# A change to a kernel

A Trainium2 kernel in raw Bass. Each change is traced through the code before it is run; then its result is given, and at the end why.

## The inputs

From the reference program:

~~~python
kernel_name = 'mk_xattn_ffn_d2_seqx_r8_a6c5c4'
~~~

The reference program's inputs, by name, type and shape:

~~~text
x: float32 [4, 256, 256]
ctx_2048: float32 [4, 256, 256]
itok_BxS_0_1023: int32 [4, 256]
mask_BxSxS2_ff0: float32 [4, 256, 256]
L0_xattn_wq: float32 [256, 256]
L0_xattn_bq: float32 [256]
L0_xattn_wk: float32 [256, 256]
L0_xattn_bk: float32 [256]
L0_xattn_wv: float32 [256, 256]
L0_xattn_bv: float32 [256]
L0_xattn_wo: float32 [256, 256]
L0_xattn_bo: float32 [256]
L0_ffn_Wg: float32 [8, 256, 256]
L0_ffn_Wu: float32 [8, 256, 256]
L0_ffn_Wd: float32 [8, 256, 256]
L0_ffn_Wr: float32 [256, 8]
L0_ffn_temperature: float32 [1]
L1_xattn_W_kvc: float32 [256, 64]
L1_xattn_W_dq: float32 [256, 96]
L1_xattn_W_uq: float32 [96, 2048]
L1_xattn_W_qr: float32 [96, 1024]
L1_xattn_W_uk: float32 [64, 2048]
L1_xattn_W_kr: float32 [64, 64]
L1_xattn_W_uv: float32 [64, 2048]
L1_xattn_W_o: float32 [2048, 256]
L1_ffn_ln1_w: float32 [256]
L1_ffn_ln2_w: float32 [256]
L1_ffn_Wq: float32 [256, 4096]
L1_ffn_Wk: float32 [256, 512]
L1_ffn_Wv: float32 [256, 512]
L1_ffn_Wo: float32 [4096, 256]
L1_ffn_Wr: float32 [256, 32]
L1_ffn_expert_bias: float32 [32]
L1_ffn_Wg: float32 [32, 256, 128]
L1_ffn_Wu: float32 [32, 256, 128]
L1_ffn_Wd: float32 [32, 128, 256]
L1_ffn_Wsg: float32 [256, 128]
L1_ffn_Wsu: float32 [256, 128]
L1_ffn_Wsd: float32 [128, 256]
~~~

## The kernel

This version passes the check below. Parts that the changes do not touch are left out, as marked.

~~~python
import math
from contextlib import ExitStack
import concourse.bass as bass
from concourse import mybir
F32 = mybir.dt.float32
F32R = mybir.dt.float32r
BF16 = mybir.dt.bfloat16
I32 = mybir.dt.int32
ALU = mybir.AluOpType
ACT = mybir.ActivationFunctionType
AX_X = mybir.AxisListType.X
P = 128
B, S, D = 4, 256, 256
TOK = B * S
NT = TOK // P
KD = D // P
# ... lines 17 to 20 left out
        self.nc, self.ctx, self.dram = nc, ctx, dram
        self.stage_ctx, self.stage_sems = ctx, []
    def sb(self, name, shape, dt=F32, ctx=None):
        return (ctx or self.ctx).enter_context(self.nc.sbuf_tensor(name, shape, dt))
    def sem(self, name):
        handle = self.stage_ctx.enter_context(self.nc.semaphore(name))
        self.stage_sems.append(handle)
        return handle
    def stage(self, build, reuse=False):
# ... lines 30 to 47 left out
def tokens(t):
    return slice(t * P, (t + 1) * P)
def wait_from_one(eng, sem, value):
    if value > 0:
        eng.wait_ge(sem, value)
def split3(pe, out, a, b, start, stop):
    (ah, al), (bh, bl) = a, b
    pe.matmul(out, ah, bh, start=start, stop=False, skip_group_check=True)
    pe.matmul(out, ah, bl, start=False, stop=False, skip_group_check=True)
    return pe.matmul(out, al, bh, start=False, stop=stop, skip_group_check=True)
class Group:
    def __init__(self, n, outer, inner):
        self.n, self.outer, self.inner = n, outer, inner
# ... lines 61 to 63 left out
        cur, nxt = Group(n, n // inner, n % inner), Group(n + 1, (n + 1) // inner, (n + 1) % inner)
        step(cur, nxt, edge=nxt.inner == 0, renew=cur.inner == inner - 2 and cur.outer < outer - 1)
    finish(Group(outer * inner - 1, outer - 1, inner - 1))
class Norm:
    def __init__(self, env, tag, mem, rms_weight=None, dst=None):
        self.e, self.tag, self.rms = env, tag, rms_weight
        sb = lambda n, s, d=F32: env.sb(f"{tag}_{n}", s, d, mem)
# ... lines 71 to 79 left out
        self.s_tr, self.s_hi, self.s_lo = s("xT_in_psum"), s("xT_hi_ready"), s("xT_lo_ready")
# ... lines 81 to 113 left out
    def tensor_transpose(self, pe, banks):
        for b in range(B):
            pe.wait_ge(self.s_xn, 2 * b + 2)
            if b >= 2:
                pe.wait_ge(self.s_lo, b - 1)
            bank = banks[b % 2][:].rearrange("p (k t q) -> p k t q", k=KD, t=2)
            for k in range(KD):
                for t in range(2):
                    last = pe.transpose(bank[:, k, t, :], self.xn[:, 2 * b + t, k * P:(k + 1) * P], self.e.ident[:])
            last.then_inc(self.s_tr, 1)
    def scalar_hi(self, act, banks, hi):
        for b in range(B):
            act.wait_ge(self.s_tr, b + 1)
            act.activation(hi[:, :, b * S:(b + 1) * S], banks[b % 2][:].rearrange("p (k q) -> p k q", k=KD),
                           ACT.Copy).then_inc(self.s_hi, 1)
    def vector_lo(self, dve, banks, hi, lo):
        for b in range(B):
            dve.wait_ge(self.s_hi, b + 1)
            cols = slice(b * S, (b + 1) * S)
            dve.tensor_tensor(lo[:, :, cols], banks[b % 2][:].rearrange("p (k q) -> p k q", k=KD),
                              hi[:, :, cols].bitcast(F32), ALU.subtract).then_inc(self.s_lo, 1)
# ... lines 135 to 140 left out
    def __init__(self, env, tag, mem, n, parts=1):
# ... lines 142 to 167 left out
    nc, dram, x = env.nc, env.dram, env.x
    bank = env.bank
    with ExitStack() as mem:
        sb = lambda n, s, d=F32: env.sb(f"qa_{n}", s, d, mem)
        sem = lambda n: env.sem(f"qa_{n}")
# ... lines 173 to 178 left out
        wT = sb("wT", [P, 2, KD, D], BF16)
# ... lines 180 to 207 left out
            s_wTp, s_wT, s_xTp, s_xT = sem("wT_in_psum"), sem("wT_ready"), sem("xqT_in_psum"), sem("xqT_ready")
# ... lines 209 to 396 left out
                def group(n):
                    exps(n)
                    turned(n + 1)
                    probs_turned(n)
# ... lines 401 to 453 left out
                def step(cur, nxt, edge, renew):
                    maxima(nxt.n)
                    parts(nxt.n + 1)
                    outputs(cur.n)
                    turned(nxt.n + 1)
                    probs_turned(nxt.n)
                    store(cur)
                    inverse(nxt.n)
# ... lines 462 to 523 left out
                def step(cur, nxt, edge, renew):
                    scores(nxt)
                    attend(cur.n)
                    turn(nxt.n + 1)
                    turn_probs(nxt.n)
                    turn_back(cur.n)
# ... lines 530 to 575 left out
H1, HD1, RD = 16, 128, 64
QC, KVC = 96, 64
# ... lines 578 to 580 left out
class LatentSetup:
    def __init__(self, env, mem):
        self.e = env
        sb = lambda n, s, d=F32: env.sb(f"la_{n}", s, d, mem)
        sem = lambda n: env.sem(f"la_{n}")
# ... lines 586 to 588 left out
        self.uvT2, self.wo = sb("uvT2", [P, H1, 2 * KVC]), sb("wo", [P, H1, D])
# ... lines 590 to 599 left out
    def sync_load(self, sp):
        for dst, name in self.seg_loads:
            sp.dma_start(dst[:], self.e.dram[name]).then_inc(self.s_seg, 16)
        for dst, name in self.loads:
            sp.dma_start(dst[:], self.e.dram[name]).then_inc(self.s_in, 16)
    def keep(self, mem):
        env = self.e
        sb = lambda n, s, d=F32: env.sb(f"la_{n}", s, d, mem)
        self.keys = sb("keys", [P, NT, FW])
# ... lines 609 to 615 stand in the diff
        sem = lambda n: env.sem(f"la_{n}")
        self.kvcT = sb("kvcT", [KVC, TOK])
# ... lines 618 to 620 left out
        self.exact = [sb(f"exact{i}", [P, 512]) for i in range(2)]
        self.s_kvT, self.s_kvTc, self.s_key, self.s_keyc = (sem(n) for n in (
            "kv_cT_in_psum", "kv_cT_copied", "keys_in_psum", "keys_copied"))
        self.s_turn, self.s_vhi, self.s_vlo = sem("keys_turned"), sem("vals_hi_ready"), sem("vals_lo_ready")
# ... lines 625 to 631 stand in the diff
        if n < 4:
            heads = slice(4 * n, 4 * n + 4)
# ... lines 634 to 642 stand in the diff
            for k in range(KD):
                last = pe.matmul(self.bank(c)[0:KVC, :], self.w_kvc[:, k, :], self.ctxT[:, k, c * 512:(c + 1) * 512],
# ... lines 645 to 653 left out
    def tensor_products(self, pe):
        for n in range(self.PRODUCTS):
# ... lines 656 to 659 left out
            if n < 4:
                for j in range(4):
                    h = 4 * n + j
# ... lines 663 to 672 stand in the diff
        act.wait_ge(self.s_in, self.n_in)
        act.activation(self.qr[:], self.qr[:], ACT.Copy, scale=LA_SCALE).then_inc(self.s_qrs, 1)
        act.wait_ge(self.s_qrs, 1)
        act.activation(self.wa_hi[:, :, KVC:], self.qr[:], ACT.Copy).then_inc(self.s_qrh, 1)
    def scalar_latent(self, act):
        for c in range(2):
            act.wait_ge(self.s_kvT, c + 1)
            act.activation(self.kvcT[:, c * 512:(c + 1) * 512], self.bank(c)[0:KVC, :], ACT.Copy).then_inc(self.s_kvTc, 1)
# ... lines 681 to 687 left out
    def scalar_products(self, act):
        for n in range(self.PRODUCTS):
            src, exact, hi, _, scale = self.product(n)
# ... lines 691 to 732 left out
    def gpsimd_products(self, pool):
        for n in range(self.PRODUCTS):
            _, exact, hi, lo, _ = self.product(n)
# ... lines 736 to 743 left out
I = 128
CH = 512
NC = TOK // CH
RW = 33
def experts(env, tag, layer, latent=None, out=None):
    nc, dram, x = env.nc, env.dram, env.x
    E = 8 if layer == 0 else 32
    UNITS = 16 if layer == 0 else 33
    LOOPS = 7 if layer == 0 else 15
    weights = dram[f"{tag}_weights"]
    WCOLS = 2 * KD * I + D
    with ExitStack() as mem:
        sb = lambda n, s, d=F32: env.sb(f"{tag}_{n}", s, d, mem)
        sem = lambda n: env.sem(f"{tag}_{n}")
        rms_w = sb("rms_w", [P, D]) if layer else None
        norm = Norm(env, tag, mem, rms_w)
        h_hi, h_lo = sb("h_hi", [P, KD, TOK], F32R), sb("h_lo", [P, KD, TOK], F32R)
        wr = sb("wr", [P, KD, P])
# ... lines 762 to 779 stand in the diff
        zero = sb("zero", [P, CH], BF16)
        total, no_expert = sb("total", [P, NT]), sb("no_expert", [P, NT])
        if layer == 0:
            dist, zone, rank = (sb(n, [P, NT, E]) for n in ("dist", "zone", "rank"))
            in_zone_w, fallback = sb("in_zone_w", [P, NT, E]), sb("fallback", [P, NT, E])
# ... lines 785 to 804 stand in the diff
        if latent is not None:
# ... lines 806 to 808 left out
        def _(sp):
            sp.dma_start(wr[:], dram[f"{tag}_wr"]).then_inc(s_const, 16)
            sp.dma_start(rt_bias[:], dram[f"{tag}_route"]).then_inc(s_const, 16)
            if layer:
                sp.dma_start(rms_w[:], dram["ln2_rows"]).then_inc(s_const, 16)
            else:
# ... lines 815 to 830 stand in the diff
                    sp.dma_start(out[:, 2 * g:2 * g + 2, :], x[:, 2 * g:2 * g + 2, :]).then_inc(s_out, 16)
                sp.wait_ge(s_out, 16 * (NT // 2))
        n_const = 48
        @block.gpsimd
        def _(pool):
# ... lines 836 to 839 left out
            pool.tensor_tensor(wr_lo[:], wr[:], wr_hi[:].bitcast(F32), ALU.subtract).then_inc(s_wr, 1)
            def lo_half(u, j, it):
                pool.wait_ge(s_hi, u + 1)
                if it is not None:
                    pool.wait_ge(s_down, 4 * it + 2 * j + 2)
# ... lines 845 to 857 left out
        def _(act):
# ... lines 859 to 861 left out
            act.activation(wr_hi[:], wr[:], ACT.Copy).then_inc(s_wr, 1)
            def hi_half(u, j, it, n):
                act.wait_ge(s_stage[j], 16 * n)
                if it is not None:
                    act.wait_ge(s_down, 4 * it + 2 * j + 2)
                act.activation(w_hi[j][:], stage[j][:], ACT.Copy).then_inc(s_hi, 1)
            if latent is not None:
                latent.scalar_weights(act)
# ... lines 870 to 881 stand in the diff
                act.wait_ge(s_dist, 1)
                act.activation(in_zone_w[:], dist[:], ACT.Exp, scale=-1.0 / 0.1).then_inc(s_ex, 1)
                act.activation(fallback[:], dist[:], ACT.Exp, scale=-1.0 / 0.3).then_inc(s_ex, 1)
# ... lines 885 to 897 stand in the diff
        @block.vector
        def _(dve):
# ... lines 900 to 906 stand in the diff
            taken = [0]
            def link(ins):
                taken[0] += 1
                ins.then_inc(s_step, 1)
                dve.wait_ge(s_step, taken[0])
            if latent is not None:
                latent.vector_bias(dve)
            row = lambda v, n: v.unsqueeze(2).broadcast_to([P, NT, n])
            if layer == 0:
                inh, e8 = score[:, :, 0:E], [P, NT, E, E]
                by_j = lambda v: v.unsqueeze(2).broadcast_to(e8)
                by_e = lambda v: v.unsqueeze(3).broadcast_to(e8)
# ... lines 919 to 925 stand in the diff
                link(dve.scalar_tensor_tensor(dist[:], dist[:], -1.0, dist[:], ALU.mult, ALU.max))
                dve.tensor_scalar(zone[:], inh, GOLDEN_LOWER, None, ALU.is_ge).then_inc(s_dist, 1)
# ... lines 928 to 947 left out
                link(dve.tensor_tensor(in_zone_w[:], in_zone_w[:], fallback[:], ALU.add))
                link(dve.tensor_reduce(total[:], in_zone_w[:], AX_X, ALU.add))
# ... lines 950 to 956 stand in the diff
                                       ALU.add))
                for t in range(NT):
                    dve.max(best[:, t, :], wrest[:, t, 0:E]).then_inc(s_z, 1)
# ... lines 960 to 964 left out
                link(dve.tensor_tensor(wrest[:, :, 0:E], wrest[:, :, 0:E], wfull[:, :, 0:E], ALU.not_equal))
# ... lines 966 to 995 stand in the diff
            run_units(dve, unit, None, LOOPS, UNITS)
            if layer:
                dve.wait_ge(s_twice, 1)
            for g in range(NT // 2):
                dve.wait_ge(s_down, NC * UNITS - 1 + g // (NT // 2 // NC))
                dve.tensor_tensor(x[:, 2 * g:2 * g + 2, :], Y[g][:].rearrange("p (t d) -> p t d", t=2),
                                  x[:, 2 * g:2 * g + 2, :], ALU.add).then_inc(s_add, 1)
            dve.wait_ge(s_add, NT // 2)
        @block.tensor
# ... lines 1005 to 1011 stand in the diff
            for c in range(NC):
# ... lines 1013 to 1024 stand in the diff
# ... lines 1025 to 1028 left out
            def gate_up_part(u, c, j, n):
                cols = slice(c * CH, (c + 1) * CH)
# ... lines 1031 to 1051 stand in the diff
                    t = c * (CH // P) + q
                    last = split3(pe, Y[t // 2][:, (t % 2) * D:(t % 2 + 1) * D],
# ... lines 1054 to 1089 stand in the diff
    for it in range(0, loops):
# ... lines 1091 to 1102 left out
HG = 4
NG = H1 // HG
def latent_attention(env, setup):
    nc, x = env.nc, env.x
    keys, vals, bias, key_cos, key_sin = setup.keys, setup.vals, setup.bias, setup.key_cos, setup.key_sin
    wa_hi, wa_lo, c_hi, c_lo, w_dq = setup.wa_hi, setup.wa_lo, setup.c_hi, setup.c_lo, setup.w_dq
    with ExitStack() as mem:
        sb = lambda n, s, d=F32: env.sb(f"la_{n}", s, d, mem)
        sem = lambda n: env.sem(f"la_{n}")
        bank = env.bank
# ... lines 1113 to 1120 left out
        s_s, s_max, s_exp, s_inv, s_prob = (sem(n) for n in (
# ... lines 1122 to 1127 stand in the diff
            sb = lambda n, s, d=F32: env.sb(f"la_{n}", s, d, prep)
            norm = Norm(env, "la", prep)
            w_dq_hi, w_dq_lo = sb("w_dq_hi", [P, KD, P], F32R), sb("w_dq_lo", [P, KD, P], F32R)
            h_hi, h_lo = sb("h_hi", [P, KD, TOK], F32R), sb("h_lo", [P, KD, TOK], F32R)
# ... lines 1132 to 1134 left out
            def _(pool):
                pool.wait_ge(s_wdq, 1)
                pool.tensor_tensor(w_dq_lo[:], w_dq[:], w_dq_hi[:].bitcast(F32), ALU.subtract).then_inc(s_wdq, 1)
# ... lines 1138 to 1149 left out
            def _(dve):
                norm.vector_normalise(dve)
                norm.vector_lo(dve, bank[0:2], h_hi, h_lo)
                for n in range(2):
                    dve.wait_ge(s_kTh, n + 1)
                    cols = slice(n * 512, (n + 1) * 512)
                    dve.tensor_tensor(kT_lo[:, cols], bank[4 + n][:], kT_hi[:, cols].bitcast(F32),
                                      ALU.subtract).then_inc(s_kTl, 1)
                for c in range(2):
                    dve.wait_ge(s_qch, c + 1)
                    cols = slice(c * 512, (c + 1) * 512)
# ... lines 1161 to 1164 left out
            def _(pe):
# ... lines 1166 to 1171 left out
                for c in range(2):
                    pe.wait_ge(norm.s_lo, 2 * c + 2)
                    cols = slice(c * 512, (c + 1) * 512)
# ... lines 1175 to 1180 left out
        sb = lambda n, s, d=F32: env.sb(f"la_{n}", s, d, mem)
# ... lines 1182 to 1184 left out
        rot_a, rot_b = sb("rot_a", [P, 2, HG, RD]), sb("rot_b", [P, 2, HG, RD])
        qT_hi, qT_lo = sb("qT_hi", [P, 2, HG, P], F32R), sb("qT_lo", [P, 2, HG, P], F32R)
# ... lines 1187 to 1215 stand in the diff
                for t in range(2):
                    act.wait_ge(s_q, 2 * n + t + 1)
                    act.activation(q[:, t], bank[t][:].rearrange("p (h f) -> p h f", h=HG), ACT.Copy).then_inc(s_qc, 1)
            def q_high(n):
                for t in range(2):
                    act.wait_ge(s_qT, 2 * n + t + 1)
                    act.activation(qT_hi[:, t], heads(bank[t]), ACT.Copy).then_inc(s_qTh, 1)
# ... lines 1223 to 1231 left out
                    act.activation(pT_view(pT_hi, u), pT_bank(u), ACT.Copy).then_inc(s_pTh, 1)
# ... lines 1233 to 1239 stand in the diff
                exps(0)
            def step(cur, nxt, edge, renew):
                q_copies(nxt.n)
                pT_high(cur.n)
                q_high(nxt.n)
                outputs_high(cur.n)
                exps(nxt.n)
# ... lines 1247 to 1251 left out
        def _(dve):
# ... lines 1253 to 1286 left out
            def pT_low(n):
                for u in range(4):
# ... lines 1289 to 1299 stand in the diff
                dve.tensor_tensor(rows2, Y[:].rearrange("p (t d) -> p t d", t=2), rows2, ALU.add).then_inc(s_add, 1)
# ... lines 1301 to 1306 left out
            def step(cur, nxt, edge, renew):
# ... lines 1308 to 1314 stand in the diff
                    value_slot(nxt.n, nxt.outer)
                maxima(nxt.n)
# ... lines 1317 to 1323 stand in the diff
        @block.tensor
        def _(pe):
# ... lines 1326 to 1338 left out
            def scores(g):
                cols = bass.ts(g.outer, S)
# ... lines 1341 to 1347 stand in the diff
                        out = bank[4 + u][:, j * S:(j + 1) * S]
                        split3(pe, out, (qT_hi[:, t, h, :], qT_lo[:, t, h, :]), (kT_hi[:, cols], kT_lo[:, cols]),
# ... lines 1350 to 1372 left out
                    last.then_inc(s_o, 1)
# ... lines 1374 to 1384 stand in the diff
                turn_q(0)
                scores(first)
            def step(cur, nxt, edge, renew):
                project(nxt)
                turn_probs(cur.n)
                turn_q(nxt.n)
                attend(cur)
                scores(nxt)
                output(cur)
# ... lines 1394 to 1398 left out
NKV, REP, HD = 4, 8, 128
QKV = (REP + 2) * HD
NR = REP + 1
TURNS = [(), (0, 1), (2, 3), (4, 5), (6,), (7,)]
def grouped_attention(env):
    nc, dram, x = env.nc, env.dram, env.x
    SCALE = 1.0 / math.sqrt(HD)
    half = HD // 2
    bank = env.bank
    with ExitStack() as mem:
        sb = lambda n, s, d=F32: env.sb(f"ga_{n}", s, d, mem)
        sem = lambda n: env.sem(f"ga_{n}")
        h_hi, h_lo = sb("h_hi", [P, KD, TOK + S], F32R), sb("h_lo", [P, KD, TOK + S], F32R)
# ... lines 1412 to 1414 left out
        w_hi, w_lo = sb("w_hi", [P, KD, QKV], F32R), sb("w_lo", [P, KD, QKV], F32R)
        wo_hi, wo_lo = sb("wo_hi", [P, REP, D], F32R), sb("wo_lo", [P, REP, D], F32R)
        s_const, s_stage, s_stwo = sem("constants_loaded"), sem("w_loaded"), sem("wo_loaded")
# ... lines 1418 to 1479 left out
        oT_hi, oT_lo = sb("oT_hi", [P, REP, S], F32R), sb("oT_lo", [P, REP, S], F32R)
# ... lines 1481 to 1488 left out
        s_o, s_oh, s_ol = sem("oT_in_psum"), sem("oT_hi_ready"), sem("oT_lo_ready")
        s_y, s_add = sem("y_in_psum"), sem("residual_added")
        TILE_COLS = ((0, slice(0, P)), (1, slice(P, P + S)))
        Y = bank[7]
# ... lines 1493 to 1508 left out
            def normalise(n):
                for h in range(REP):
                    pool.wait_ge(s_inv, REP * n + h + 1)
                    for t, cols in TILE_COLS:
                        pool.tensor_tensor(prob[:, h, cols], prob[:, h, cols],
                                           rinv[:, h, t:t + 1].broadcast_to([P, cols.stop - cols.start]),
                                           ALU.mult).then_inc(s_prob, 1)
# ... lines 1516 to 1523 left out
            def step(cur, nxt, edge, renew):
                rotate(nxt.n)
                if renew:
                    w_low(pool, nxt.outer + 1)
                normalise(nxt.n)
                if edge:
                    wo_low(nxt.outer)
# ... lines 1531 to 1587 left out
            def step(cur, nxt, edge, renew):
                for m in range(2 * NCH):
                    project(nxt.n, m)
                    for h in TURNS[m]:
                        pT_copy(cur.n, h)
                outputs(cur.n)
                if renew:
                    act.wait_ge(s_q, 2 * NCH * nxt.n + 2 * NCH)
                    w_high(act, nxt.outer + 1)
                scored(nxt.n, nxt.inner)
                if edge:
                    wo_high(nxt.outer)
# ... lines 1600 to 1622 left out
            def outputs_low(n, pairs):
                for p in pairs:
                    dve.wait_ge(s_oh, 4 * n + p + 1)
                    dve.tensor_tensor(oT_lo[:, 2 * p:2 * p + 2, :], bank[p][:].rearrange("p (h n) -> p h n", h=2),
                                      oT_hi[:, 2 * p:2 * p + 2, :].bitcast(F32), ALU.subtract).then_inc(s_ol, 1)
# ... lines 1628 to 1673 left out
            def step(cur, nxt, edge, renew):
                pT_low(cur.n, range(0, 4))
                rope(nxt.n, (0,))
                pT_low(cur.n, range(4, REP))
                outputs_low(cur.n, (0, 1))
                rope(nxt.n, (1,))
                outputs_low(cur.n, (2, 3))
                def between():
                    residual(cur.n, cur.inner)
                    keep_values(nxt.n)
                scored(nxt.n, between)
# ... lines 1685 to 1777 left out
            def step(cur, nxt, edge, renew):
                for m in range(2 * NCH):
                    project(nxt, m)
                    for h in TURNS[m]:
                        turn_probs(cur.n, h)
                attend(cur.n, lambda p: p < 2 and pe.wait_ge(s_qc, 2 * NCH * nxt.n + 2 * NCH - 1 + p))
                pe.wait_ge(s_wolo, cur.outer + 1)
                output(cur.n, 0)
                output(cur.n, 1)
                scored(nxt.n, lambda i: output(cur.n, i))
# ... lines 1788 to 1797 left out
        env = Env(nc, ctx, dram)
        env.x = env.sb("x", [P, NT, D])
        env.ident, env.ident_bf = env.sb("ident", [P, P]), env.sb("ident_bf", [P, P], BF16)
        env.minus_half = env.sb("minus_half", [P, NT])
        env.bank = [ctx.enter_context(nc.psum_tensor(f"bank{i}", [P, 512], F32)) for i in range(8)]
        env.s_x, env.s_const = env.sem("x_loaded"), env.sem("identities_loaded")
# ... lines 1804 to 1820 left out
        env.x_in = env.sb("x_in", [P, NT, D])
# ... lines 1822 to 1826 left out
def layout(i):
    import numpy as np
    bf = mybir.dt.np(BF16)
# ... lines 1830 to 1848 left out
    d["f0_route"] = c(np.broadcast_to(i["L0_ffn_temperature"], (P, 32)))
# ... lines 1850 to 1859 stand in the diff
    d["mask"] = tok(i["mask_BxSxS2_ff0"])
    d["ctxT"] = c(i["ctx_2048"].reshape(TOK, KD, P).transpose(2, 1, 0))
    d["w_kvc"] = c(kmaj(i["L1_xattn_W_kvc"]))
    d["w_dq"] = np.zeros((P, KD, P), np.float32)
    d["w_dq"][:, :, :QC] = kmaj(i["L1_xattn_W_dq"])
# ... lines 1865 to 1871 stand in the diff
    d["la_cos"], d["la_sin"] = rotary(RD)
    d["seg"] = c(i["itok_BxS_0_1023"].reshape(NT, P).T)
# ... lines 1874 to 1888 left out
        np.concatenate([a, b], axis=1).astype(np.float32).reshape(S // P, P, width).transpose(1, 0, 2))
    cos, sin = np.cos(ang.astype(np.float64)), np.sin(ang.astype(np.float64))
    return lay(cos, cos), lay(-sin, sin)
def kernel(**inputs):
# ... lines 1893 to 1897 left out
    dram = {k[3:]: nc.dram_tensor(k, v.shape, mybir.dt.from_np(v.dtype), kind="ExternalInput").ap()
# ... lines 1899 to 1904 left out
~~~

## The check

Each version is built for the chip and then run in the instruction-level simulator with its race detector on. The run must end, and the outputs must be finite and agree with the reference within bounds. A version can fail by a data race, a semaphore race, a deadlock, NaN or inf, wrong values, a read of memory that it has not written, or a refusal by the build. The simulator fills memory that was never written with NaN and refuses most reads of bytes that still belong to an earlier tile.

## Change 1, to the kernel above

~~~diff
--- before.py
+++ after.py
@@ -609,7 +609,7 @@
         self.bias = sb("bias", [P, NT, S], BF16)
         self.vals = sb("vals", [P, NT, 2, KVC], F32R)
         self.wa_hi, self.wa_lo = sb("wa_hi", [QC, H1, FW], F32R), sb("wa_lo", [QC, H1, FW], F32R)
-        self.c_hi, self.c_lo = sb("c_hi", [P, H1, D], F32R), sb("c_lo", [P, H1, D], F32R)
+        self.c_hi, self.c_lo = sb("c_hi", [P, H1 // 2, D], F32R), sb("c_lo", [P, H1 // 2, D], F32R)
     def begin(self, mem):
         env = self.e
         sb = lambda n, s, d=F32: env.sb(f"la_{n}", s, d, mem)
@@ -625,7 +625,7 @@
         self.s_qrs, self.s_qrh, self.s_qrl = sem("qr_scaled"), sem("qr_hi_ready"), sem("qr_lo_ready")
         self.s_p, self.s_pe, self.s_ph, self.s_pl = (sem(n) for n in (
             "product_in_psum", "product_copied", "product_hi_ready", "product_lo_ready"))
-    PRODUCTS = 12
+    PRODUCTS = 8
     def bank(self, n):
         return self.e.bank[n % 4]
     def product(self, n):
@@ -634,9 +634,9 @@
             view = lambda v: v[0:QC, 0:4 * KVC].rearrange("p (h c) -> p h c", h=4)
             return view(self.bank(n)[:]), view(self.exact[n % 2][:]), self.wa_hi[:, heads, 0:KVC], \
                 self.wa_lo[:, heads, 0:KVC], LA_SCALE
-        heads = slice(2 * n - 8, 2 * n - 6)
+        pairs = slice(2 * n - 8, 2 * n - 6)
         view = lambda v: v.rearrange("p (h d) -> p h d", h=2)
-        return view(self.bank(n)[:]), view(self.exact[n % 2][:]), self.c_hi[:, heads, :], self.c_lo[:, heads, :], 1.0
+        return view(self.bank(n)[:]), view(self.exact[n % 2][:]), self.c_hi[:, pairs, :], self.c_lo[:, pairs, :], 1.0
     def tensor_latent(self, pe):
         pe.wait_ge(self.s_in, self.n_in)
         for c in range(2):
@@ -663,10 +663,10 @@
                     last = pe.matmul(self.bank(n)[0:QC, j * KVC:(j + 1) * KVC], self.uqT[:, h, :], self.ukT[:, h, :],
                                      start=True, stop=True)
             else:
-                for j in range(2):
-                    h = 2 * n - 8 + j
-                    last = pe.matmul(self.bank(n)[:, j * D:(j + 1) * D], self.uvT2[:, h, :], self.wo[:, h, :],
-                                     start=True, stop=True)
+                for j in range(4):
+                    h = 4 * n - 16 + j
+                    last = pe.matmul(self.bank(n)[:, j // 2 * D:(j // 2 + 1) * D], self.uvT2[:, h, :], self.wo[:, h, :],
+                                     start=j % 2 == 0, stop=j % 2 == 1)
             last.then_inc(self.s_p, 1)
         pe.wait_ge(self.s_ph, self.PRODUCTS)
     def scalar_weights(self, act):
@@ -762,18 +762,17 @@
         wr_hi, wr_lo = sb("wr_hi", [P, KD, P], F32R), sb("wr_lo", [P, KD, P], F32R)
         rt_bias = sb("rt_bias", [P, 32])
         logitT = sb("logitT", [32, TOK])
-        NS = 8 if layer == 0 else RW
-        sel = sb("sel", [3 * RW, NS * P], BF16)
         score = sb("score", [P, NT, 32])
         wfull = sb("wfull", [P, NT, RW])
-        wpart = sb("wpart", [P, NT, 3, RW], BF16)
         wrest = sb("wrest", [P, NT, RW])
-        wT = sb("wT", [3 * RW, TOK], BF16)
+        wT = sb("wT", [RW, TOK])
+        w_dram = nc.dram_tensor(f"{tag}_w_rows", (RW, TOK), F32, kind="Internal").ap()
+        wb = [sb(f"wb{j}", [P, TOK]) for j in range(2)]
         stage = [sb(f"stage{j}", [P, WCOLS]) for j in range(2)]
         w_hi = [sb(f"w_hi{j}", [P, WCOLS], F32R) for j in range(2)]
         w_lo = [sb(f"w_lo{j}", [P, WCOLS], F32R) for j in range(2)]
         sg = sb("silu_gate", [P, CH])
-        gu = sb("gate_up", [P, CH])
+        sgw = sb("silu_weighted", [P, CH])
         act_f = sb("act_f", [P, CH])
         act_hi = [sb(f"act_hi{c}", [P, CH], F32R) for c in range(NC)]
         act_lo = [sb(f"act_lo{c}", [P, CH], F32R) for c in range(NC)]
@@ -785,20 +784,24 @@
             pairs, before = sb("pairs", [P, NT, E, E]), sb("before", [P, E, E])
         else:
             best = sb("best", [P, NT, 8])
-        s_sel, s_out = sem("selector_loaded"), sem("result_stored")
+        s_out = sem("result_stored")
+        s_wd, s_wbl = sem("w_rows_stored"), [sem(f"w_rows_loaded{j}") for j in range(2)]
         s_const, s_wr, s_stage = sem("const_loaded"), sem("wr_split"), [sem(f"stage_loaded{j}") for j in range(2)]
         s_lg, s_lgc, s_lgt = sem("logitsT_in_psum"), sem("logitsT_copied"), sem("logits_in_psum")
         s_sc, s_step, s_z = sem("scores_ready"), sem("route_step"), sem("logits_scaled")
         s_dist, s_ex = sem("distance_ready"), sem("route_exps_ready")
-        s_wpart, s_wTp, s_wT = sem("w_parts_ready"), sem("wT_in_psum"), sem("wT_ready")
+        s_weights, s_wTp, s_wT = sem("row_weights_ready"), sem("wT_in_psum"), sem("wT_ready")
         s_hi, s_lo = sem("unit_hi_ready"), sem("unit_lo_ready")
-        s_gate, s_up, s_wb = sem("gate_in_psum"), sem("up_in_psum"), sem("w_rows_in_psum")
-        s_sg, s_gu, s_act = sem("silu_ready"), sem("gate_up_ready"), sem("act_ready")
+        s_gate, s_up = sem("gate_in_psum"), sem("up_in_psum")
+        s_sg, s_sgw, s_act = sem("silu_ready"), sem("silu_weighted_ready"), sem("act_ready")
         s_ahi, s_alo = sem("act_hi_ready"), sem("act_lo_ready")
         s_down, s_zero, s_zd = sem("down_done"), sem("zero_ready"), sem("y_zeroed")
         s_add, s_twice = sem("residual_added"), sem("input_added_again")
         Y = env.bank[0:4]
-        GATE, UP, WB, X7 = env.bank[4:8]
+        GATE, UP = env.bank[4:8:2], env.bank[5:8:2]
+        FREE = [GATE[1], UP[1]]
+        PER = 2 if layer == 0 else 1
+        ROWS = UNITS // PER
         gate_w = lambda w, k: w[:, k * I:(k + 1) * I]
         up_w = lambda w, k: w[:, (KD + k) * I:(KD + k + 1) * I]
         down_w = lambda w: w[:, 2 * KD * I:]
@@ -815,16 +818,26 @@
                 sp.dma_start(before[:], dram["before"]).then_inc(s_const, 16)
             for j in range(2):
                 sp.dma_start(stage[j][:], weights[j]).then_inc(s_stage[j], 16)
-            sp.dma_start(sel[:], dram["sel"][:, 0:NS * P]).then_inc(s_sel, 16)
-            def load(u, j, it):
-                sp.wait_ge(s_hi, 2 * it + j + 1)
-                sp.wait_ge(s_lo, 2 * it + j + 1)
-                sp.dma_start(stage[j][:], weights[u]).then_inc(s_stage[j], 16)
-            for it in range(0, (UNITS - 2) // 2):
-                for j in range(2):
-                    load(2 * it + 2 + j, j, it)
-            if UNITS % 2:
-                load(UNITS - 1, 0, (UNITS - 3) // 2)
+            def load(u):
+                sp.wait_ge(s_hi, u - 1)
+                sp.wait_ge(s_lo, u - 1)
+                sp.dma_start(stage[u % 2][:], weights[u]).then_inc(s_stage[u % 2], 16)
+            def load_rows(r):
+                if r >= 2:
+                    sp.wait_ge(s_act, NC * PER * (r - 1))
+                sp.dma_start(wb[r % 2][:], w_dram[r:r + 1, :].broadcast_to([P, TOK])).then_inc(s_wbl[r % 2], 16)
+            for u in (2, 3):
+                load(u)
+            sp.wait_ge(s_wT, 2)
+            sp.dma_start(w_dram, wT[:]).then_inc(s_wd, 16)
+            sp.wait_ge(s_wd, 16)
+            for r in range(2):
+                load_rows(r)
+            for u in range(UNITS):
+                if u + 4 < UNITS:
+                    load(u + 4)
+                if u % PER == PER - 1 and u // PER + 2 < ROWS:
+                    load_rows(u // PER + 2)
             if out is not None:
                 for g in range(NT // 2):
                     sp.wait_ge(s_add, g + 1)
@@ -870,12 +883,12 @@
                 latent.scalar_latent(act)
             for j in range(2):
                 hi_half(j, j, None, 1)
-            norm.scalar_hi(act, [GATE, UP], h_hi)
+            norm.scalar_hi(act, [GATE[0], UP[0]], h_hi)
             if latent is not None:
                 latent.scalar_keys(act)
             for c in range(NC):
                 act.wait_ge(s_lg, c + 1)
-                act.activation(logitT[:, c * CH:(c + 1) * CH], [WB, X7][c][0:32, :], ACT.Copy).then_inc(s_lgc, 1)
+                act.activation(logitT[:, c * CH:(c + 1) * CH], FREE[c][0:32, :], ACT.Copy).then_inc(s_lgc, 1)
             if layer == 0:
                 act.wait_ge(s_z, 1)
                 act.activation(score[:, :, 0:E], score[:, :, 0:E], ACT.Sigmoid).then_inc(s_sc, 1)
@@ -885,13 +898,13 @@
                 latent.scalar_products(act)
             else:
                 act.wait_ge(s_lgt, 1)
-                act.activation(score[:], WB[:, 0:NT * 32].rearrange("p (t e) -> p t e", e=32),
+                act.activation(score[:], FREE[0][:, 0:NT * 32].rearrange("p (t e) -> p t e", e=32),
                                ACT.Sigmoid).then_inc(s_sc, 1)
             def unit(n):
                 n, c = n
                 act.wait_ge(s_gate, n + 1)
-                wait_from_one(act, s_gu, n)
-                act.activation(sg[:], GATE[:], ACT.Silu).then_inc(s_sg, 1)
+                wait_from_one(act, s_sgw, n)
+                act.activation(sg[:], GATE[c][:], ACT.Silu).then_inc(s_sg, 1)
                 act.wait_ge(s_act, n + 1)
                 act.activation(act_hi[c][:], act_f[:], ACT.Copy).then_inc(s_ahi, 1)
             run_units(act, unit, hi_half, LOOPS, UNITS)
@@ -900,7 +913,7 @@
             if layer:
                 dve.wait_ge(s_const, n_const)
             norm.vector_normalise(dve)
-            norm.vector_lo(dve, [GATE, UP], h_hi, h_lo)
+            norm.vector_lo(dve, [GATE[0], UP[0]], h_hi, h_lo)
             dve.memset(zero[:], 0.0).then_inc(s_zero, 1)
             if layer:
                 dve.tensor_tensor(x[:], x[:], env.x_in[:], ALU.add).then_inc(s_twice, 1)
@@ -919,7 +932,7 @@
                 dve.wait_ge(s_const, n_const)
                 link(dve.reciprocal(total[:, 0:1], rt_bias[:, 0:1]))
                 dve.wait_ge(s_lgt, 1)
-                dve.tensor_scalar(inh, WB[:, 0:NT * 32].rearrange("p (t e) -> p t e", e=32)[:, :, 0:E],
+                dve.tensor_scalar(inh, FREE[0][:, 0:NT * 32].rearrange("p (t e) -> p t e", e=32)[:, :, 0:E],
                                   total[:, 0:1], None, ALU.mult).then_inc(s_z, 1)
                 dve.wait_ge(s_sc, 1)
                 link(dve.tensor_scalar(dist[:], inh, GOLDEN_CENTER, None, ALU.subtract))
@@ -950,7 +963,7 @@
                 link(dve.tensor_scalar(total[:], total[:], 1e-8, None, ALU.max))
                 link(dve.reciprocal(total[:], total[:]))
                 link(dve.memset(wfull[:], 0.0))
-                link(dve.tensor_tensor(wfull[:, :, 0:E], in_zone_w[:], row(total[:], E), ALU.mult))
+                dve.tensor_tensor(wfull[:, :, 0:E], in_zone_w[:], row(total[:], E), ALU.mult).then_inc(s_weights, 1)
             else:
                 dve.wait_ge(s_sc, 1)
                 link(dve.tensor_tensor(wrest[:, :, 0:E], score[:], rt_bias[:].unsqueeze(1).broadcast_to([P, NT, E]),
@@ -966,30 +979,20 @@
                 link(dve.tensor_tensor(score[:], score[:], wrest[:, :, 0:E], ALU.mult))
                 link(dve.tensor_reduce(total[:], score[:], AX_X, ALU.add))
                 link(dve.reciprocal(total[:], total[:]))
-                link(dve.tensor_tensor(wfull[:, :, 0:E], score[:], row(total[:], E), ALU.mult))
                 link(dve.memset(wfull[:, :, E:E + 1], 1.0))
-            steps = [0]
-            def step(ins):
-                steps[0] += 1
-                ins.then_inc(s_wpart, 1)
-                dve.wait_ge(s_wpart, steps[0])
-            step(dve.tensor_copy(wpart[:, :, 0, :], wfull[:]))
-            step(dve.tensor_tensor(wrest[:], wfull[:], wpart[:, :, 0, :], ALU.subtract))
-            step(dve.tensor_copy(wpart[:, :, 1, :], wrest[:]))
-            step(dve.tensor_tensor(wfull[:], wrest[:], wpart[:, :, 1, :], ALU.subtract))
-            step(dve.tensor_copy(wpart[:, :, 2, :], wfull[:]))
+                dve.tensor_tensor(wfull[:, :, 0:E], score[:], row(total[:], E), ALU.mult).then_inc(s_weights, 1)
             for h in range(2):
                 dve.wait_ge(s_wTp, h + 1)
-                dve.tensor_copy(wT[:, h * CH:(h + 1) * CH],
-                                [WB, X7][h][:].bitcast(BF16)[0:3 * RW, 0:CH]).then_inc(s_wT, 1)
+                dve.tensor_copy(wT[:, h * CH:(h + 1) * CH], FREE[h][0:RW, :]).then_inc(s_wT, 1)
             def unit(n):
                 n, c = n
+                r = n // (NC * PER)
+                dve.wait_ge(s_wbl[r % 2], 16 * (r // 2) + 16)
+                dve.wait_ge(s_sg, n + 1)
+                dve.tensor_tensor(sgw[:], wb[r % 2][:, c * CH:(c + 1) * CH], sg[:], ALU.mult).then_inc(s_sgw, 1)
                 dve.wait_ge(s_up, n + 1)
-                dve.wait_ge(s_sg, n + 1)
-                dve.tensor_tensor(gu[:], UP[:], sg[:], ALU.mult).then_inc(s_gu, 1)
-                dve.wait_ge(s_wb, n + 1)
-                dve.wait_ge(s_gu, n + 1)
-                dve.tensor_tensor(act_f[:], WB[:], gu[:], ALU.mult).then_inc(s_act, 1)
+                dve.wait_ge(s_sgw, n + 1)
+                dve.tensor_tensor(act_f[:], UP[c][:], sgw[:], ALU.mult).then_inc(s_act, 1)
                 dve.wait_ge(s_ahi, n + 1)
                 dve.tensor_tensor(act_lo[c][:], act_f[:], act_hi[c][:].bitcast(F32),
                                   ALU.subtract).then_inc(s_alo, 1)
@@ -1005,7 +1008,7 @@
         def _(pe):
             if latent is not None:
                 latent.tensor_latent(pe)
-            norm.tensor_transpose(pe, [GATE, UP])
+            norm.tensor_transpose(pe, [GATE[0], UP[0]])
             if latent is not None:
                 latent.tensor_keys(pe)
             pe.wait_ge(s_wr, 2)
@@ -1013,12 +1016,12 @@
                 pe.wait_ge(norm.s_lo, 2 * c + 2)
                 cols = slice(c * CH, (c + 1) * CH)
                 for k in range(KD):
-                    last = split3(pe, [WB, X7][c][:], (wr_hi[:, k, :], wr_lo[:, k, :]),
+                    last = split3(pe, FREE[c][:], (wr_hi[:, k, :], wr_lo[:, k, :]),
                                   (h_hi[:, k, cols], h_lo[:, k, cols]), k == 0, k == KD - 1)
                 last.then_inc(s_lg, 1)
             pe.wait_ge(s_lgc, 2)
             for t in range(NT):
-                last = pe.transpose(WB[:, t * 32:(t + 1) * 32], logitT[:, tokens(t)], env.ident[0:32, 0:32])
+                last = pe.transpose(FREE[0][:, t * 32:(t + 1) * 32], logitT[:, tokens(t)], env.ident[0:32, 0:32])
             last.then_inc(s_lgt, 1)
             if latent is not None:
                 latent.tensor_products(pe)
@@ -1031,21 +1034,14 @@
                 h = [(h_hi[:, k, cols], h_lo[:, k, cols]) for k in range(KD)]
                 if c == 0:
                     pe.wait_ge(s_lo, u + 1)
-                wait_from_one(pe, s_sg, n)
+                wait_from_one(pe, s_sg, n - 1)
                 for k in range(KD):
-                    last = split3(pe, GATE[:], (gate_w(w_hi[j], k), gate_w(w_lo[j], k)), h[k], k == 0, k == KD - 1)
+                    last = split3(pe, GATE[c][:], (gate_w(w_hi[j], k), gate_w(w_lo[j], k)), h[k], k == 0, k == KD - 1)
                 last.then_inc(s_gate, 1)
-                wait_from_one(pe, s_gu, n)
+                wait_from_one(pe, s_act, n - 1)
                 for k in range(KD):
-                    last = split3(pe, UP[:], (up_w(w_hi[j], k), up_w(w_lo[j], k)), h[k], k == 0, k == KD - 1)
+                    last = split3(pe, UP[c][:], (up_w(w_hi[j], k), up_w(w_lo[j], k)), h[k], k == 0, k == KD - 1)
                 last.then_inc(s_up, 1)
-            def weight_rows(c, n, e):
-                cols = slice(c * CH, (c + 1) * CH)
-                wait_from_one(pe, s_act, n)
-                pe.matmul(WB[:], sel[:, bass.ds(e * P, P)], wT[:, cols], start=True, stop=True).then_inc(s_wb, 1)
-            def up_part(u, c, j, n, e):
-                gate_up_part(u, c, j, n)
-                weight_rows(c, n, e)
             def down_part(c, j, n):
                 pe.wait_ge(s_alo, n + 1)
                 for q in range(CH // P):
@@ -1054,36 +1050,23 @@
                                   (act_hi[c][:, tokens(q)], act_lo[c][:, tokens(q)]),
                                   (down_w(w_hi[j]), down_w(w_lo[j])), False, False)
                 last.then_inc(s_down, 1)
-            of = (lambda it, j: it) if layer == 0 else (lambda it, j: 2 * it + j)
             pe.wait_ge(norm.s_lo, B)
             gate_up_part(0, 0, 0, 0)
-            pe.wait_ge(s_wpart, 5)
+            pe.wait_ge(s_weights, 1)
             pe.wait_ge(s_lgc, 2)
+            pe.wait_ge(s_sc, 1)
             for h in range(2):
                 for q in range(4):
                     t = 4 * h + q
-                    last = pe.transpose([WB, X7][h][:].bitcast(BF16)[0:3 * RW, q * P:(q + 1) * P],
-                                        wpart[:, t, :, :].rearrange("p a e -> p (a e)"), env.ident_bf[:])
+                    last = pe.transpose(FREE[h][0:RW, q * P:(q + 1) * P], wfull[:, t, :], env.ident[:])
                 last.then_inc(s_wTp, 1)
             pe.wait_ge(s_wT, 2)
-            pe.wait_ge(s_sc, 1)
-            pe.wait_ge(s_sel, 16)
-            weight_rows(0, 0, 0)
-            for it in range(0, LOOPS):
-                for j in range(2):
-                    u = 2 * it + j
-                    up_part(u, 1, j, 2 * u + 1, of(it, j))
-                    down_part(0, j, 2 * u)
-                    nxt = (of(it, 1) if j == 0 else of(it + 1, 0))
-                    up_part(u + 1, 0, 1 - j, 2 * u + 2, nxt)
-                    down_part(1, j, 2 * u + 1)
-            for u in range(2 * LOOPS, UNITS):
+            for u in range(UNITS):
                 j = u % 2
-                e = u // 2 if layer == 0 else u
-                up_part(u, 1, j, 2 * u + 1, e)
+                gate_up_part(u, 1, j, 2 * u + 1)
                 down_part(0, j, 2 * u)
                 if u + 1 < UNITS:
-                    up_part(u + 1, 0, 1 - j, 2 * u + 2, (u + 1) // 2 if layer == 0 else u + 1)
+                    gate_up_part(u + 1, 0, 1 - j, 2 * u + 2)
                 down_part(1, j, 2 * u + 1)
 def run_units(eng, unit, refill, loops, units):
     unit((0, 0))
@@ -1122,6 +1105,7 @@
             "scores_in_psum", "max_ready", "exp_ready", "row_inverse_ready", "prob_ready"))
         s_pT, s_pTh, s_pTl = sem("pT_in_psum"), sem("pT_hi_ready"), sem("pT_lo_ready")
         s_o, s_oh, s_ol = sem("oT_in_psum"), sem("oT_hi_ready"), sem("oT_lo_ready")
+        s_olow, s_oT = sem("low_part_copied"), sem("parts_summed")
         s_y, s_add = sem("y_in_psum"), sem("residual_added")
         half = RD // 2
         with ExitStack() as prep:
@@ -1187,29 +1171,39 @@
         prob = sb("prob", [P, 4, 2, S])
         nmax, rsum, rinv = sb("nmax", [P, 4, 2]), sb("rsum", [P, 4, 2]), sb("rinv", [P, 4, 2])
         pT_hi, pT_lo = sb("pT_hi", [P, 2, HG, S], F32R), sb("pT_lo", [P, 2, HG, S], F32R)
-        oT_hi, oT_lo = sb("oT_hi", [P, HG, S], F32R), sb("oT_lo", [P, HG, S], F32R)
+        o_low = sb("o_low", [P, 2, 2 * S])
+        oT = sb("oT", [P, 2, S])
+        oT_hi, oT_lo = sb("oT_hi", [P, 2, S], F32R), sb("oT_lo", [P, 2, S], F32R)
         block = mem.enter_context(nc.Block())
         TURNED = (bank[3], bank[4], bank[5], bank[2])
         Y = bank[2]
         pT_bank = lambda u: TURNED[u][:].rearrange("p (k j n) -> p k j n", k=2, j=2)
         heads = lambda tile: tile[:].rearrange("p (h n) -> p h n", h=HG)
-        oT_bank = lambda p: bank[6 + p][:].rearrange("p (h n) -> p h n", h=2)
         def pT_view(t, u):
             h, p = u // 2, u % 2
             return t[:, :, 2 * p:2 * p + 2, h * P:(h + 1) * P]
         @block.gpsimd
         def _(pool):
-            def group(n):
+            def rope_sum(n):
                 for t in range(2):
                     pool.wait_ge(s_rot, 6 * n + 3 * t + 3)
                     pool.tensor_tensor(q[:, t, :, KVC:], rot_a[:, t], rot_b[:, t], ALU.add).then_inc(s_roped, 1)
+            def normalise(n):
                 for u in range(4):
                     pool.wait_ge(s_inv, 4 * n + u + 1)
                     pool.tensor_tensor(prob[:, u], prob[:, u], rinv[:, u, :].unsqueeze(2).broadcast_to([P, 2, S]),
                                        ALU.mult).then_inc(s_prob, 1)
-            group(0)
+            def outputs_low(n):
+                for p in range(2):
+                    pool.wait_ge(s_oh, 2 * n + p + 1)
+                    pool.tensor_tensor(oT_lo[:, p], oT[:, p], oT_hi[:, p].bitcast(F32), ALU.subtract).then_inc(s_ol, 1)
+            rope_sum(0)
+            normalise(0)
             for n in range(0, B * NG - 1):
-                group(n + 1)
+                rope_sum(n + 1)
+                outputs_low(n)
+                normalise(n + 1)
+            outputs_low(B * NG - 1)
         @block.scalar
         def _(act):
             def q_copies(n):
@@ -1233,7 +1227,10 @@
             def outputs_high(n):
                 for p in range(2):
                     act.wait_ge(s_o, 2 * n + p + 1)
-                    act.activation(oT_hi[:, 2 * p:2 * p + 2, :], oT_bank(p), ACT.Copy).then_inc(s_oh, 1)
+                    act.activation(o_low[KVC:, p], bank[6 + p][KVC:, :], ACT.Copy).then_inc(s_olow, 1)
+                for p in range(2):
+                    act.wait_ge(s_oT, 4 * n + 2 * p + 2)
+                    act.activation(oT_hi[:, p], oT[:, p], ACT.Copy).then_inc(s_oh, 1)
             def begin(first):
                 q_copies(0)
                 q_high(0)
@@ -1289,11 +1286,15 @@
                     dve.wait_ge(s_pTh, 4 * n + u + 1)
                     dve.tensor_tensor(pT_view(pT_lo, u), pT_bank(u), pT_view(pT_hi, u).bitcast(F32),
                                       ALU.subtract).then_inc(s_pTl, 1)
-            def outputs_low(n):
+            def outputs_summed(n):
                 for p in range(2):
-                    dve.wait_ge(s_oh, 2 * n + p + 1)
-                    dve.tensor_tensor(oT_lo[:, 2 * p:2 * p + 2, :], oT_bank(p), oT_hi[:, 2 * p:2 * p + 2, :].bitcast(F32),
-                                      ALU.subtract).then_inc(s_ol, 1)
+                    dve.wait_ge(s_olow, 2 * n + p + 1)
+                    if p == 0:
+                        wait_from_one(dve, s_ol, 2 * n)
+                    for j in range(2):
+                        cols = slice(j * S, (j + 1) * S)
+                        dve.tensor_tensor(oT[j * KVC:(j + 1) * KVC, p], bank[6 + p][0:KVC, cols], o_low[KVC:, p, cols],
+                                          ALU.add).then_inc(s_oT, 1)
             def residual(n, b):
                 dve.wait_ge(s_y, n + 1)
                 rows2 = x[:, bass.ds(2 * b, 2), :]
@@ -1308,7 +1309,7 @@
                 rotate(nxt.n)
                 pT_low(cur.n)
                 q_low(nxt.n)
-                outputs_low(cur.n)
+                outputs_summed(cur.n)
                 if renew:
                     query_slot(nxt.n + 1, nxt.outer + 1)
                 if edge:
@@ -1317,7 +1318,7 @@
                 residual(cur.n, cur.outer)
             def finish(last):
                 pT_low(last.n)
-                outputs_low(last.n)
+                outputs_summed(last.n)
                 residual(last.n, last.outer)
             pipelined(dve, B, NG, begin, step, finish)
             dve.wait_ge(s_add, B * NG + 1)
@@ -1341,7 +1342,7 @@
                 for u in range(4):
                     t, p = u // 2, u % 2
                     if u == 2:
-                        wait_from_one(pe, s_ol, 2 * g.n)
+                        wait_from_one(pe, s_oT, 4 * g.n)
                     pe.wait_ge(s_qTl, 2 * g.n + t + 1)
                     for j in range(2):
                         h = 2 * p + j
@@ -1374,11 +1375,10 @@
             def output(g):
                 pe.wait_ge(s_ol, 2 * g.n + 2)
                 for t in range(2):
-                    for h in range(HG):
-                        head = bass.ds(g.inner * HG * D + h * D, D)
-                        last = split3(pe, Y[:, t * D:(t + 1) * D], (oT_hi[:, h, tokens(t)], oT_lo[:, h, tokens(t)]),
-                                      (c_hi[:].rearrange("p h d -> p (h d)")[:, head],
-                                       c_lo[:].rearrange("p h d -> p (h d)")[:, head]), h == 0, h == HG - 1)
+                    for p in range(2):
+                        pair = g.inner * 2 + p
+                        last = split3(pe, Y[:, t * D:(t + 1) * D], (oT_hi[:, p, tokens(t)], oT_lo[:, p, tokens(t)]),
+                                      (c_hi[:, pair, :], c_lo[:, pair, :]), p == 0, p == 1)
                 last.then_inc(s_y, 1)
             def begin(first):
                 project(first)
@@ -1850,10 +1850,6 @@
     d["f1_route"] = c(rows(i["L1_ffn_expert_bias"]))
     d["ln2_rows"] = c(rows(i["L1_ffn_ln2_w"]))
     d["before"] = c(rows(np.tril(np.ones((8, 8), np.float32), -1)))
-    sel = np.zeros((3, RW, RW, P), np.float32)
-    for e in range(RW):
-        sel[:, e, e, :] = 1
-    d["sel"] = sel.reshape(3 * RW, RW * P).astype(bf)
     d["wq_wo"] = c(np.concatenate([i[f"L0_xattn_w{n}"].reshape(2, P, D) for n in "qo"]).transpose(1, 0, 2))
     d["wkvT"] = c(np.concatenate([kmaj(i[f"L0_xattn_w{n}"].T) for n in "kv"], axis=2))
     d["l0_bias"] = c(rows(np.stack([i[f"L0_xattn_b{n}"] for n in "qkvo"])))
@@ -1865,7 +1861,9 @@
     d["uqT"] = c(i["L1_xattn_W_uq"].reshape(QC, H1, HD1).transpose(2, 1, 0))
     d["ukT"] = c(i["L1_xattn_W_uk"].reshape(KVC, H1, HD1).transpose(2, 1, 0))
     uvT = i["L1_xattn_W_uv"].reshape(KVC, H1, HD1).transpose(2, 1, 0)
-    d["uvT2"] = c(np.concatenate([uvT, uvT], axis=2))
+    uvT2 = np.zeros((HD1, H1, 2 * KVC), np.float32)
+    uvT2[:, 0::2, 0:KVC], uvT2[:, 1::2, KVC:] = uvT[:, 0::2], uvT[:, 1::2]
+    d["uvT2"] = uvT2
     d["la_wo"] = c(i["L1_xattn_W_o"].reshape(H1, HD1, D).transpose(1, 0, 2))
     d["qr"] = c(i["L1_xattn_W_qr"].reshape(QC, H1, RD))
     d["key_w"] = c(np.concatenate([np.eye(KVC, dtype=np.float32), i["L1_xattn_W_kr"]], axis=1))
~~~

### Trace

1. Hunks in order.
- `keep`: `c_hi`, `c_lo` go from 16 to 8 slots of [P, D].
- `PRODUCTS` 12 to 8; `product` slices `pairs`.
- `tensor_products`: four matmuls per product, two per half bank.
- `experts` buffers: `sel`, `wpart`, `gu` go; `wT` becomes fp32 [33, 1024]; DRAM `w_dram`, `wb[0..1]` and `sgw` come.
- Semaphores: `s_wd`, `s_wbl`, `s_weights`, `s_sgw` come; `s_sel`, `s_wpart`, `s_wb`, `s_gu` go.
- Banks: `GATE` = 4, 6; `UP` = 5, 7; `FREE` = 6, 7.
- Sync queue: new load order, row store, row broadcasts.
- ACT, DVE and PE unit loops use bank `c`; the selector matmul goes.
- `latent_attention`: `o_low`, `oT`, `s_olow`, `s_oT`; the low half moves to gpsimd; `output` contracts head pairs.
- `layout`: `sel` goes, `uvT2` is interleaved with zeros.

2. Products. For n=4, `pairs` is 0:2 and `h = 4 * n - 16 + j` is 0..3; n=5 gives 2:4 and 4..7; n=7 gives 6:8 and 12..15. All 8 pairs and 16 heads are covered. Even heads fill `uvT2` columns 0:64, odd heads 64:128, so j=0 and j=1 add into one [128, 256] area, each contributing zero to the other's rows. Does the start at j=2 spoil columns 0:256? It clears bits over the whole bank, as the Trainium skill's PSUM page says, but not data, and j=1 has already closed the first pair. Clean.

3. Bank map. Old WB and X7 were banks 6 and 7; `FREE` is the same pair, and `[GATE[0], UP[0]]` is the old 4 and 5. `gate_up_part(0, 0, 0, 0)` fills 4 and 5 only, so the row transposes into 6 and 7 do not meet it. Could a transpose into bank 6 overtake the logits read there? `pe.wait_ge(s_sc, 1)` now stands before it; in layer 1 that is the read itself, in layer 0 ACT waited `s_z` from the DVE read. Closed.

4. Row weights. In layer 0 the memset of `wfull` is linked, then the last product increments `s_weights`. In layer 1 column 32 is memset with a link, then columns 0:32 are written with the increment. At `s_weights` 1 all 33 columns are complete. The transpose input [128, 33] with fp32 `ident` gives [33, 128]; four per bank fill 512 fp32 columns, exactly 2 KiB. DVE copies `FREE[h][0:RW, :]` into `wT`; both halves give `s_wT` 2, which holds PE off banks 6 and 7 before n=1.

5. DRAM trip. Is the store ordered with the broadcasts? `sp.wait_ge(s_wT, 2)`, store, `sp.wait_ge(s_wd, 16)`, then `load_rows(0)`. The full 16 means that all data landed, by the Trainium skill's DMA page. All 33 rows are written; a repeated source is allowed there.

6. Reuse of `wb`. Row r+2 waits `s_act` at `NC * PER * (r - 1)` for its own index. Layer 1, r=2: 2, both parts of unit 0. Layer 0, r=2: 4, units 0 and 1. r=7 in layer 0: 24, n=0..23, rows 0..5, so row 5 has been consumed. DVE reads `wb` in the sgw product before `act_f` of that n, and waits `s_sgw` between them. The DVE wait is 16 for rows 0 and 1, 32 for rows 2 and 3; two loads of one parity are never in flight together, so no foreign increment can satisfy it.

7. Sync deadlock? `load(2)` and `load(3)` need hi and lo of units 0 and 1, made before the units; neither depends on `s_wT`. At loop u, `load(u + 4)` needs `s_hi` u+3, thus the refill of unit u+2, which waits `s_down` 2u+2. That needs n up to 2u+1, and if the refill stands after the next unit part in queue order, also row of unit u+1. Layer 1, u=0: rows 0 and 1 are loaded; u=1: row 2 was issued at u=0; in general up to u+1. Layer 0, u=3: unit 4 needs row 2, issued at u=1. The last layer 1 load is 32 at u=28, last row 32 at u=30. The body of `run_units` is left out, but a refill of u+2 must precede n=2u+4, the first user, so row u+1 is the most it can require. No cycle.

8. Stage buffers. `load(u)` waits both halves of unit u-2 through `u - 1`, so `stage[u % 2]` is free and its previous arrival was already waited for.

9. Gate and up banks. PE n waits `s_sg` n-1, silu of n-2, the last user of `GATE[c]`; `s_act` n-1 is the last read of `UP[c]`. n=2: 1 and 1; n=31: 30 and 30. `sg` is overwritten after `s_sgw` n, the read in n-1. `sgw` is overwritten after DVE saw `s_ahi` n, which follows `s_act` n. `act_hi[c]` at n is written after `s_gate` n+1; PE places `down_part` of n-2 before that gate, and matmuls complete in program order. No overlap.

10. Output parts. Rows 0:64 and 64:128 of banks 6+p were formerly summed through a duplicated `uvT2`. Now ACT copies rows 64: into `o_low`, and DVE writes row 0:64 plus `o_low` to `oT[j * KVC:(j + 1) * KVC, p]`. Head j of pair p is column block j, the old "p (h n)" order. `pair = g.inner * 2 + p` runs 0..7 and matches the rows of `c_hi`. The unwritten rows 0:64 of `o_low` are never read.

11. Is the DVE operand mix legal? in0 is PSUM from partition 0, in1 is SBUF from 64, output at 0 or 64. The Trainium skill's VectorE page says that the compiler back end compares SBUF inputs' start partitions; only one input is in SBUF here, so nothing differs, and it is not an A instruction either. One PSUM input is within the limit. gpsimd's new subtract touches SBUF only.

12. Counts. `s_oT` gains 4 per group; ACT waits 4n+2 and 4n+4, covering both j. PE scores at u=2 waits 4n, so all reads of banks 6 and 7 for n-1 are finished, ACT's included through `s_olow`. For `oT` at n, DVE waits `s_ol` 2n, so gpsimd and hence ACT finished n-1. `o_low` at n follows ACT's own wait for `s_oT` 4n. `oT_hi` at n follows `s_o` of n, behind PE's `output` of n-1.

13. Queue cycle in attention? ACT issues both `o_low` copies before waiting `s_oT`. gpsimd does `rope_sum(n + 1)` first, which `turn_q` needs, then `outputs_low(n)`, then `normalise(n + 1)`. `s_oh` precedes `exps(nxt)` on ACT, and DVE sums before `maxima`. For n=15 `outputs_low` stands after the loop; the ACT finish is left out. No cycle on the printed lines.

14. Space per partition. Experts layer 0: 6608 bytes more, against 16384 less for `c_hi` and `c_lo`; layer 1: 208 more. Attention: 2048 more, 16384 less. The total cannot be formed; growth is negligible.

15. Weighing. No fault was found. The riskiest accesses are the DVE sum with mixed start partitions, closed by having only one SBUF input, and the row broadcast, closed by the `s_wd` wait and the `s_act` guard. Residual doubt rests on left-out lines and builder checks. The forecast is a pass.

Verdict before the run: it passes the check (chance of passing: 87 in 100).

### Result

The version passed the check. It also gave the right result on a Trainium2 chip.

## Why change 1 passed

A near version failed with a data race:

~~~text
RaceCondition: Single-core race (core 0)
READ(f0_wfull) without proper synchronization with prior op WRITE(f0_wfull) which is DVE instruction #469, but this READ is only synchronized with DVE instructions through #467.
Prior Instruction I-3105 : DVE Memset wait:S[f0_route_step]>=25 out=[dt.float32@f0_wfull_set:[[264, 128], [1, 264]]] mode=Const constant=0  update:S[f0_route_step]++1
[cut]
~~~

From that version to this one (the hunks that bear on the fault; 2 others are left out):

~~~diff
--- before.py
+++ after.py
@@ -791,5 +791,5 @@
         s_sc, s_step, s_z = sem("scores_ready"), sem("route_step"), sem("logits_scaled")
         s_dist, s_ex = sem("distance_ready"), sem("route_exps_ready")
-        s_wTp, s_wT = sem("wT_in_psum"), sem("wT_ready")
+        s_weights, s_wTp, s_wT = sem("row_weights_ready"), sem("wT_in_psum"), sem("wT_ready")
         s_hi, s_lo = sem("unit_hi_ready"), sem("unit_lo_ready")
         s_gate, s_up = sem("gate_in_psum"), sem("up_in_psum")
@@ -802,5 +802,4 @@
         FREE = [GATE[1], UP[1]]
         PER = 2 if layer == 0 else 1
-        ROUTE_STEPS = 24 if layer == 0 else 6
         ROWS = UNITS // PER
         gate_w = lambda w, k: w[:, k * I:(k + 1) * I]
@@ -965,5 +964,5 @@
                 link(dve.reciprocal(total[:], total[:]))
                 link(dve.memset(wfull[:], 0.0))
-                link(dve.tensor_tensor(wfull[:, :, 0:E], in_zone_w[:], row(total[:], E), ALU.mult))
+                dve.tensor_tensor(wfull[:, :, 0:E], in_zone_w[:], row(total[:], E), ALU.mult).then_inc(s_weights, 1)
             else:
                 dve.wait_ge(s_sc, 1)
@@ -981,6 +980,6 @@
                 link(dve.tensor_reduce(total[:], score[:], AX_X, ALU.add))
                 link(dve.reciprocal(total[:], total[:]))
-                link(dve.tensor_tensor(wfull[:, :, 0:E], score[:], row(total[:], E), ALU.mult))
                 link(dve.memset(wfull[:, :, E:E + 1], 1.0))
+                dve.tensor_tensor(wfull[:, :, 0:E], score[:], row(total[:], E), ALU.mult).then_inc(s_weights, 1)
             for h in range(2):
                 dve.wait_ge(s_wTp, h + 1)
@@ -1054,5 +1053,5 @@
             pe.wait_ge(norm.s_lo, B)
             gate_up_part(0, 0, 0, 0)
-            pe.wait_ge(s_step, ROUTE_STEPS)
+            pe.wait_ge(s_weights, 1)
             pe.wait_ge(s_lgc, 2)
             pe.wait_ge(s_sc, 1)
~~~

The easiest place to break was the handover of `wfull` from DVE to PE. PE transposes all 33 columns, so it must wait for the last write.

In the near version PE waited with `pe.wait_ge(s_step, ROUTE_STEPS)`, and `ROUTE_STEPS` was 24 in layer 0. The message shows the zeroing memset, DVE #469, itself waiting for `f0_route_step` >= 25. So 25 linked steps precede it, the memset is the 26th, and the multiply into `wfull[:, :, 0:E]` is the 27th. A wait of 24 orders the read only through #467, as the message says. It lets PE read before both the memset and the multiply.

The passing version has no total to count. In layer 0 `link(dve.memset(wfull[:], 0.0))` completes before the multiply is issued, and only the multiply carries `.then_inc(s_weights, 1)`. In layer 1 the linked memset of column `E` precedes the multiply that carries the increment. `pe.wait_ge(s_weights, 1)` therefore covers every column.

The deciding rule is that a wait which alone orders a reader on another engine behind a chain of writes must reach the increment of the last writer, or one that can only follow its completion. It comes from the code and the message. The PSUM page adds that an increment attached to an engine instruction fires on its completion. The pass on the chip is reported; no chip run of the near version is reported.

The trace in hindsight. Step 4 decided it: it followed both layers to the single increment on the last write of `wfull` and found all 33 columns complete at `s_weights` 1. The reuse thresholds in steps 6, 9 and 12 and the byte sums in step 14 recount correctly. Step 7 rested on the left-out body of `run_units`. Step 13 rested on the left-out `turn_q` and on ACT's left-out finish. The passing run settles that no deadlock arises there and that the build accepts the DVE sum with operands starting at different partitions. The chip result separately shows the right output there.

To carry over. When a change replaces the waits between a chain of writes and a reader on another engine, check that the new wait reaches the last write's increment in each layer, counting every linked step if the wait is a total.
